# A change to a kernel

A Trainium2 kernel in raw Bass. Each change is traced through the code before it is run; then its result is given, and at the end why.

## The inputs

From the reference program:

~~~python
kernel_name = 'mk_xattn_ffn_d4_seqx_r8_7c3b1a'
~~~

The reference program's inputs, by name, type and shape:

~~~text
x: float32 [64, 64, 128]
ctx_1024: float32 [64, 64, 128]
itok_BxS2_0_2047: int32 [64, 64]
mask_Bx16xSxS2_ff0: float32 [64, 16, 64, 64]
mask_1x1xSxS2_ik1: int32 [1, 1, 64, 64]
L0_xattn_W_q: float32 [128, 256]
L0_xattn_W_k: float32 [128, 256]
L0_xattn_W_v: float32 [128, 128]
L0_xattn_W_o: float32 [128, 128]
L0_xattn_lambda_q1: float32 [16, 8]
L0_xattn_lambda_k1: float32 [16, 8]
L0_xattn_lambda_q2: float32 [16, 8]
L0_xattn_lambda_k2: float32 [16, 8]
L0_xattn_rms_scale: float32 [8]
L0_ffn_ln1_g: float32 [128]
L0_ffn_ln1_b: float32 [128]
L0_ffn_w1: float32 [512, 128]
L0_ffn_b1: float32 [512]
L0_ffn_ln2_g: float32 [512]
L0_ffn_ln2_b: float32 [512]
L0_ffn_w2: float32 [128, 512]
L0_ffn_b2: float32 [128]
L1_xattn_wq: float32 [128, 128]
L1_xattn_bq: float32 [128]
L1_xattn_wk: float32 [128, 128]
L1_xattn_bk: float32 [128]
L1_xattn_wv: float32 [128, 128]
L1_xattn_bv: float32 [128]
L1_xattn_wo: float32 [128, 128]
L1_xattn_bo: float32 [128]
L1_ffn_w_router: float32 [128, 8]
L1_ffn_w_up: float32 [7, 128, 512]
L1_ffn_w_gate: float32 [7, 128, 512]
L1_ffn_w_down: float32 [7, 512, 128]
L1_ffn_ws_up: float32 [128, 512]
L1_ffn_ws_gate: float32 [128, 512]
L1_ffn_ws_down: float32 [512, 128]
L2_xattn_Wq_w: float32 [128, 128]
L2_xattn_Wq_b: float32 [128]
L2_xattn_Wk_w: float32 [128, 128]
L2_xattn_Wk_b: float32 [128]
L2_xattn_Wv_w: float32 [128, 128]
L2_xattn_Wv_b: float32 [128]
L2_xattn_Wo_w: float32 [128, 128]
L2_xattn_Wo_b: float32 [128]
L2_ffn_Wr: float32 [128, 64]
L2_ffn_br: float32 [64]
L2_ffn_Wup: float32 [64, 128, 32]
L2_ffn_bup: float32 [64, 32]
L2_ffn_Wgate: float32 [64, 128, 32]
L2_ffn_bgate: float32 [64, 32]
L2_ffn_Wdown: float32 [64, 32, 128]
L2_ffn_bdown: float32 [64, 128]
L3_xattn_Wq: float32 [128, 128]
L3_xattn_bq: float32 [128]
L3_xattn_Wk: float32 [128, 128]
L3_xattn_bk: float32 [128]
L3_xattn_Wv: float32 [128, 128]
L3_xattn_bv: float32 [128]
L3_xattn_Wo: float32 [128, 128]
L3_xattn_bo: float32 [128]
L3_ffn_gate_w: float32 [64, 128]
L3_ffn_gate_bias: float32 [64]
L3_ffn_w_gate: float32 [64, 128, 64]
L3_ffn_w_up: float32 [64, 128, 64]
L3_ffn_w_down: float32 [64, 64, 128]
~~~

## The kernel

This version passes the check below. Parts that the changes do not touch are left out, as marked.

~~~python
from contextlib import ExitStack
import concourse.bass as bass
from concourse import mybir
ALU = mybir.AluOpType
ACT = mybir.ActivationFunctionType
AX = mybir.AxisListType
F32 = mybir.dt.float32
BF16 = mybir.dt.bfloat16
I32 = mybir.dt.int32
U32 = mybir.dt.uint32
P = 128
BATCH, SEQ, D = 64, 64, 128
TOK = BATCH * SEQ
NT = TOK // P
HEADS, DH = 16, 8
# ... lines 16 to 18 left out
class Memory:
    def __init__(self, nc, stack):
        self.nc, self.stack, self.part, self.sems = nc, stack, "", []
        sb = self.kept
# ... lines 23 to 25 left out
        self.ident = sb("ident", [P, P], F32)
        self.identb = sb("identb", [P, P], BF16)
# ... lines 28 to 34 left out
    def kept(self, name, shape, dt):
        return self.stack.enter_context(self.nc.sbuf_tensor("kept_" + name, shape, dt))
    def sem(self, name):
        self.sems.append(self.nc.alloc_semaphore(name=f"{self.part}_{name}"))
        return self.sems[-1]
# ... lines 40 to 44 left out
    def __init__(self, eng, sem, base=0):
        self.eng, self.sem, self.base, self.n = eng, sem, base, 0
# ... lines 47 to 50 left out
def wait_past(eng, sem, value):
    if not isinstance(value, int) or value > 0:
        eng.wait_ge(sem, value)
# ... lines 54 to 106 left out
def layer_norm(nc, m, part, to_xT=True, router=None, rows=None, also=None, measured=True):
    m.part = part
    with ExitStack() as own:
# ... lines 110 to 114 left out
        psT = own.enter_context(nc.psum_tensor(part + "psT", [P, 2, 512], F32))
# ... lines 116 to 125 left out
        groups = NT // 4
        with nc.Block() as block:
# ... lines 128 to 196 left out
            def _(pe):
                if not to_xT:
                    return
                def turn(g, u, n):
                    pe.wait_ge(hat_ready, g + 1)
                    wait_past(pe, hatT_taken, g - 1)
                    for j in range(4):
                        last = pe.transpose(psT[:, u, j * D:(j + 1) * D], xh[:, u, j, :], m.ident[:, :])
                    last.then_inc(hatT_ready, 1)
# ... lines 206 to 216 left out
HV = 16
LAMBDA_INIT = 0.8
WIDTH = 64
REGIONS = 8
def attention(nc, m, part, norm, wq, wk, wv, wo=None, bq=None, bk=None, bv=None, bo=None,
              keep_mask=None, add_mask=None, lams=None, Oall=None):
# ... lines 223 to 225 left out
    M = NT * CH
    VW = D // CH
    W = VW // (2 * REGIONS // 2)
    LS = 2 if diff else 1
    LP = LS + 1
    with ExitStack() as own:
        def sb(name, shape, dt=F32):
            return own.enter_context(nc.sbuf_tensor(f"{part}_{name}", shape, dt))
        def pb(name, shape, dt=F32):
            return own.enter_context(nc.psum_tensor(f"{part}_{name}", shape, dt))
        Wq, Wk, Wv = sb("Wq", [P, CH * P]), sb("Wk", [P, CH * P]), sb("Wv", [P, D])
        qmask = sb("qmask", [P, 2])
        cst = sb("cst", [P, 2, 2, 2, SEQ])
        QM = sb("QM", [P, 2, 2, 2, SEQ])
        KM = sb("KM", [P, 2, 2, 2, SEQ])
        RW = 2 * (W + 1)
        WIDE = max(RW, WIDTH)
        VZ = sb("VZ", [P, 2, REGIONS * RW + WIDE - RW])
# ... lines 244 to 246 left out
        mx, rs, spare = sb("mx", [P, HV]), sb("rs", [P, HV]), sb("spare", [P, 1])
        On = sb("On", [P, 2 * HV // 2, W])
        if diff:
# ... lines 250 to 252 left out
            Z = sb("Z", [P, 2, 2, 512])
            mx2 = sb("mx2", [P, 2, HV])
        else:
            Wo, OT = sb("Wo", [P, D]), sb("OT", [P, P])
            bqc, bkc, bvc = sb("bq", [P, 1]), sb("bk", [P, 1]), sb("bv", [P, 1])
            bvm, bias = sb("bvm", [P, P]), sb("bias", [P, D])
# ... lines 259 to 279 left out
        psS = pb("psS", [P, 4, 512])
        psT = pb("psT", [P, 2, 512])
        psP = pb("psP", [P, 512])
        psO = pb("psO", [P, 512])
# ... lines 284 to 286 left out
        chained, prepared = m.sem("chained"), m.sem("prepared")
        staged, carried, qk_done, qk_taken, v_done, v_taken = (m.sem(n) for n in (
            "staged", "carried", "qk_done", "qk_taken", "v_done", "v_taken"))
        scored, s_taken, shifted, exped, turned, pt_ready = (m.sem(n) for n in (
            "scored", "s_taken", "shifted", "exped", "turned", "pt_ready"))
        maxed, summed, inverted, normed, folded, ot_taken = (m.sem(n) for n in (
            "maxed", "summed", "inverted", "normed", "folded", "ot_taken"))
        biased, y_ready, x_added = m.sem("biased"), m.sem("y_ready"), m.sem("x_added")
        dots_ready, lam_exps, mask_in, half_in = m.sem("dots_ready"), m.sem("lam_exps"), *(
# ... lines 296 to 299 left out
        PERIOD = 4
        run = lambda eng, stages: pipelined(eng, M, stages, period=PERIOD)
        at_most = lambda v: min(v, M) if isinstance(v, int) else v
        def tile_of(s, n):
            return PERIOD // CH * n + s // CH
        with nc.Block() as block:
# ... lines 306 to 319 left out
            def _(pool):
# ... lines 321 to 324 left out
                def stage_ctx(i, s, n):
# ... lines 326 to 330 left out
                    if not diff:
                        mine = m.X[:, bass.ds(i, 1), :].rearrange("p a d -> p (a d)")
# ... lines 333 to 341 left out
            def _(pe):
# ... lines 343 to 347 left out
                def project_qk(i, s, n):
# ... lines 349 to 354 left out
                def project_v(i, s, n):
# ... lines 356 to 364 left out
                def score(i, s, n):
                    pe.wait_ge(qk_taken, i + 1)
                    for a in range(2):
                        wait_past(pe, s_free, 2 * i - 1 + a)
                        for g in (2 * a, 2 * a + 1):
                            rows = slice(32 * g, 32 * g + 32)
                            for b in range(2):
                                last = pe.matmul(psS[:, g, b * P:b * P + P], QM[rows, s % 2, b, :, :].rearrange("p h q -> p (h q)"),
                                                 KM[rows, s % 2, b, :, :].rearrange("p j k -> p (j k)"), start=True, stop=True)
                        last.then_inc(scored, 1)
                def turn(i, s, n):
                    for a in range(2):
                        pe.wait_ge(exped, 2 * i + a + 1)
                        wait_past(pe, pt_ready, 2 * i - 1 + a)
                        for r in range(4):
                            last = pe.transpose(psT[:, a, r * P:r * P + P], E[:, s % 2, a, r * P:r * P + P], m.ident[:, :])
                        last.then_inc(turned, 1)
                def weigh(i, s, n):
                    pe.wait_ge(pt_ready, 2 * i + 2)
                    pe.wait_ge(v_taken, i + 1)
# ... lines 385 to 389 left out
                def fold(i, s, n):
                    pe.wait_ge(normed, i + 1)
                    for b in range(2):
                        mine = On[:, 8 * b:8 * b + 8, :].rearrange("p r w -> p (r w)")
                        if diff:
                            last = pe.matmul(psO[64 * b:64 * b + 64, OTP], m.fold[:, :], mine, start=True, stop=True)
                        else:
                            last = pe.matmul(psO[:, SUMS + 64 * b:SUMS + 64 * b + 64], mine, m.fold[:, :], start=True, stop=True)
                    last.then_inc(folded, 1)
                def project_out(i, s, n):
                    pe.wait_ge(ot_taken, i + 1)
                    pe.matmul(psO[:, 0:D], OT[:, :], Wo[:, :], start=True, stop=True).then_inc(y_ready, 1)
                if diff:
                    run(pe, [(LS, score), (-2, fold), (LP, project_qk), (0, project_v), (0, turn), (-1, weigh)])
                else:
                    run(pe, [(LS, score), (LP, project_qk), (-2, fold), (0, project_v), (-2, project_out), (0, turn), (-1, weigh)])
            @block.scalar
            def _(act):
                if diff:
                    act.wait_ge(dots_ready, 1)
                    act.activation(lamv[:, 0, 0:HEADS], lamv[:, 1, 0:HEADS], ACT.Exp)
                    act.activation(lamv[:, 2, 0:HEADS], lamv[:, 3, 0:HEADS], ACT.Exp).then_inc(lam_exps, 1)
                def take_v(i, s, n):
                    act.wait_ge(v_done, i + 1)
                    act.wait_ge(qk_taken, at_most(i + LP + 1))
                    wait_past(act, summed, i - 1)
                    v = psP[:, 2 * P:2 * P + 2 * VW].rearrange("p (r j w) -> p r j w", r=REGIONS, w=W)
                    for j in range(2):
                        last = act.activation(regions(s % 2)[:, :, j, 0:W], v[:, :, j, :], ACT.Copy, scale=m.half_mask[:, j:j + 1])
                    last.then_inc(v_taken, 1)
                def exponent(i, s, n):
                    for a in range(2):
                        act.wait_ge(shifted, 2 * i + a + 1)
                        act.activation(E[:, s % 2, a, :], E[:, s % 2, a, :], ACT.Exp,
                                       scale=1.0 if diff else QK_SCALE).then_inc(exped, 1)
                def take_pt(i, s, n):
                    wait_past(act, summed, i - 1)
                    for a in range(2):
                        act.wait_ge(turned, 2 * i + a + 1)
                        act.activation(PT[:, s % 2, 4 * a:4 * a + 4, :].rearrange("p r q -> p (r q)"), psT[:, a, :], ACT.Copy).then_inc(pt_ready, 1)
                def take_o(i, s, n):
                    act.wait_ge(folded, i + 1)
                    if diff:
                        c = s % 2
                        act.activation(Oall[:, bass.ds(tile_of(s, n), 1), VW * c:VW * c + VW].rearrange("p a d -> p (a d)"), psO[:, OTP],
                                       ACT.Copy).then_inc(ot_taken, 1)
                        return
                    wait_past(act, y_ready, i)
                    act.activation(OT[:, :], psO[:, OTP], ACT.Copy).then_inc(ot_taken, 1)
                run(act, [(-2, take_o), (1, exponent), (0, take_pt), (0, take_v)])
            @block.vector
            def _(dve):
                chain = Chain(dve, chained)
                chain.link(dve.memset(VZ[:, :, :], 1.0))
# ... lines 444 to 447 left out
                if keep_mask is not None:
# ... lines 449 to 451 left out
                if keep_mask is not None:
                    chain.link(dve.tensor_scalar(drop[:, :], keep[:, :], 0, None, ALU.is_equal))
                if diff:
# ... lines 455 to 457 left out
                    for n in (0, 2):
                        last = dve.tensor_reduce(lamv[:, n + 1, 0:HEADS], l0[n].rearrange("p (h d) -> p h d", d=DH), AX.X, ALU.add)
                    last.then_inc(dots_ready, 1)
# ... lines 461 to 467 left out
                    dve.memset(rs[:, :], 0.0).then_inc(prepared, 2)
                else:
                    chain.link(dve.memset(bvm[:, :], 1.0))
                    dve.tensor_scalar(bvm[:, :], bvm[:, :], bvc[:, 0:1], None, ALU.mult).then_inc(prepared, 1)
                    dve.wait_ge(dots_ready, 1)
                    dve.tensor_tensor(bias[:, :], bias[:, :], psO[:, 0:D], ALU.add).then_inc(prepared, 1)
                def take_qk(i, s, n):
                    dve.wait_ge(qk_done, i + 1)
                    wait_past(dve, v_done, i - LP + 1)
                    wait_past(dve, scored, 2 * (i - 1))
                    for out, src, mask, bc in ((QM, psP[:, 0:P], qmask[:, :], 0 if diff else bqc), (KM, psP[:, P:2 * P], m.head_mask[:, 2:4], 0 if diff else bkc)):
# ... lines 479 to 484 left out
                    last.then_inc(qk_taken, 1)
                def add_masks(i, s, n):
                    dve.wait_ge(mask_in[s], 16 * n + 16)
                    wait_past(dve, shifted, 2 * (i - 1))
                    for a in range(2):
                        dve.wait_ge(scored, 2 * i + a + 1)
                        by_batch = lambda v: v.rearrange("p g (b w) -> p g b w", b=2)
                        dve.tensor_tensor(by_batch(Z[:, s % 2, a, :].rearrange("p (g w) -> p g w", g=2)), by_batch(psS[:, 2 * a:2 * a + 2, 0:256]),
                                          amask[:, s, :, 4 * a:4 * a + 4, :].rearrange("p b (g j) k -> p g b (j k)", j=2),
                                          ALU.add).then_inc(s_taken, 1)
                    for a in range(2):
                        dve.wait_ge(s_taken, 2 * i + a + 1)
                        dve.tensor_reduce(mx2[:, s % 2, 8 * a:8 * a + 8], Z[:, s % 2, a, :].rearrange("p (v k) -> p v k", k=SEQ),
                                          AX.X, ALU.max).then_inc(maxed, 1)
                def shift(i, s, n):
                    banks = [psS[:, 2 * a:2 * a + 2, 0:256].rearrange("p g (v k) -> p g v k", k=SEQ) for a in range(2)]
                    tops = [mx[:, 8 * a:8 * a + 8].rearrange("p (g v) -> p g v", g=2) for a in range(2)]
                    passes = 4 if keep_mask is not None else 2
                    if keep_mask is not None:
                        m3 = drop[:, :].unsqueeze(1).unsqueeze(1).broadcast_to([P, 2, 4, SEQ])
                        n3 = neg[:, :].unsqueeze(1).unsqueeze(1).broadcast_to([P, 2, 4, SEQ])
                        for a in range(2):
                            dve.wait_ge(scored, 2 * i + a + 1)
                            dve.memset(carrier[:, a:a + 1], 0.0)
                            dve.copy_predicated(banks[a], m3, n3).then_inc(maxed, 1)
                    for a in range(2):
                        if keep_mask is not None:
                            dve.wait_ge(maxed, passes * i + a + 1)
                        else:
                            dve.wait_ge(scored, 2 * i + a + 1)
                            wait_past(dve, shifted, 2 * i)
                        dve.tensor_reduce(tops[a], banks[a], AX.X, ALU.max).then_inc(maxed, 1)
                    for a in range(2):
                        dve.wait_ge(maxed, passes * i + passes - 1 + a)
                        wait_past(dve, turned, 2 * i - 3 + a)
                        last = dve.tensor_tensor(E[:, s % 2, a, :].rearrange("p (g v k) -> p g v k", g=2, k=SEQ), banks[a],
                                                 tops[a].unsqueeze(3).broadcast_to([P, 2, 4, SEQ]), ALU.subtract)
                        last.then_inc(shifted, 1)
                def norm(i, s, n):
# ... lines 524 to 527 left out
                    if diff:
                        dve.tensor_tensor(rs[:, :], rs[:, :], coef[:, s % 2, :, :].rearrange("p b r -> p (b r)"), ALU.mult).then_inc(inverted, 1)
                        dve.wait_ge(inverted, 2 * i + 2)
                        dve.tensor_tensor(On[:, :, :], O_[:, :, 0:W], rs[:, :].unsqueeze(2).broadcast_to([P, HV, W]), ALU.mult).then_inc(normed, 1)
                        return
                    dve.tensor_tensor(inv[:, :, :], rs[:, :].unsqueeze(2).broadcast_to([P, HV, 2]),
                                      m.half_mask[:, :].unsqueeze(1).broadcast_to([P, HV, 2]), ALU.mult).then_inc(inverted, 1)
                    dve.wait_ge(inverted, 2 * i + 2)
                    dve.tensor_tensor(On[:, :, :].rearrange("p r (h d) -> p r h d", d=DH), O_[:, :, 0:W].rearrange("p r (h d) -> p r h d", d=DH),
                                      inv[:, :, :].unsqueeze(3).broadcast_to([P, HV, 2, DH]), ALU.mult).then_inc(normed, 1)
                def residual(i, s, n):
                    dve.wait_ge(y_ready, i + 1)
                    dve.wait_ge(biased, i + 1)
                    dve.tensor_tensor(m.X[:, i, :], m.X[:, i, :], psO[:, 0:D], ALU.add).then_inc(x_added, 1)
                def measure(i, s, n):
                    dve.wait_ge(x_added, i + 1)
                    dve.bn_stats(m.stats[:, i, :], m.X[:, i, :])
                if diff:
                    run(dve, [(-2, norm), (LS, add_masks), (LP, take_qk)])
                else:
                    run(dve, [(-2, norm), (1, shift), (-2, residual), (LP, take_qk), (-3, measure)])
def attention_rows(nc, m, part, norm, wq, wk, wv, wo, bq, bk, bv, bo, keep_mask=None):
    m.part = part
    PAIRS = HEADS // 2
    PW = 2 * (DH + 1)
    OW = PAIRS * PW
    with ExitStack() as own:
        def sb(name, shape, dt=F32):
            return own.enter_context(nc.sbuf_tensor(f"{part}_{name}", shape, dt))
        def pb(name, shape, dt=F32):
            return own.enter_context(nc.psum_tensor(f"{part}_{name}", shape, dt))
        Wq, Wk, Wv, Wo = sb("Wq", [P, D]), sb("Wk", [P, D]), sb("Wv", [P, D]), sb("Wo", [P, D])
        bqc, bkc, bvc = sb("bq", [P, 1]), sb("bk", [P, 1]), sb("bv", [P, 1])
        bvm, bias = sb("bvm", [P, P]), sb("bias", [P, D])
        mask4 = sb("mask4", [P, 4])
        cst = sb("cst", [P, 2, 2, 2, SEQ])
        Q, K = sb("Q", [P, 2, P]), sb("K", [P, 2, P])
        KM = sb("KM", [P, 2, 4, P])
        VZ = sb("VZ", [P, 2 * PAIRS, 2, DH + 1])
        Z = sb("Z", [P, 2, 512])
        ET = sb("ET", [P, PAIRS, P])
        mx, rs = sb("mx", [P, HEADS]), sb("rs", [P, HEADS])
        On, OT = sb("On", [P, HEADS, DH]), sb("OT", [P, P])
# ... lines 571 to 577 stand in the diff
            sp.dma_start(Wq[:, :], wq).then_inc(loaded, 16)
            sp.dma_start(Wk[:, :], wk).then_inc(loaded, 16)
            sp.dma_start(Wv[:, :], wv).then_inc(loaded, 16)
            sp.dma_start(Wo[:, :], wo).then_inc(loaded, 16)
            for column, b in ((bqc, bq), (bkc, bk), (bvc, bv)):
                sp.dma_start(column[:, :], b.rearrange("(p a) -> p a", a=1)).then_inc(loaded, 16)
            sp.dma_start(bias[:, :], bo.partition_broadcast(P)).then_inc(loaded, 16)
            if keep_mask is not None:
                for h in range(2):
# ... lines 587 to 598 stand in the diff
        scored, maxed, shifted, turned, exped = (m.sem(n) for n in ("scored", "maxed", "shifted", "turned", "exped"))
        summed, inverted, normed, o_turned, o_taken = (m.sem(n) for n in ("summed", "inverted", "normed", "o_turned", "o_taken"))
        y_ready, x_added = m.sem("y_ready"), m.sem("x_added")
        LOADS = 16 * (8 + (2 if keep_mask is not None else 0))
        run = lambda eng, stages: pipelined(eng, NT, stages)
        at_most = lambda v: min(v, NT) if isinstance(v, int) else v
        with nc.Block() as block:
            @block.gpsimd
            def _(pool):
                pool.memset(spare[:, :], 0.0).then_inc(carried, 1)
                pool.wait_ge(carried, 1)
                pool.wait_ge(prepared, 2)
                pool.wait_ge(m.ctx_in, 16)
                def stage_ctx(i, s, n):
                    wait_past(pool, v_done, i - 1)
                    wait_past(pool, carried, i + 1)
                    pool.tensor_tensor(spare[:, :], spare[:, :], spare[:, :], ALU.add).then_inc(carried, 1)
                    tokens = m.ctxT[:, bass.ds(P * i, P)].rearrange("p (b k) -> p b k", b=2)
                    pool.tensor_copy(cst[:, s, :, :, :], tokens.unsqueeze(2).broadcast_to([P, 2, 2, SEQ])).then_inc(staged, 1)
                    mine = m.X[:, bass.ds(i, 1), :].rearrange("p a d -> p (a d)")
                    pool.tensor_tensor(mine, mine, bias[:, :], ALU.add).then_inc(biased, 1)
                def part_heads(i, s, n):
                    pool.wait_ge(qk_taken, 2 * i + 2)
                    wait_past(pool, scored, i - 1)
                    pool.tensor_tensor(KM[:, s, :, :], K[:, s, :].unsqueeze(1).broadcast_to([P, 4, P]),
                                       mask4[:, :].unsqueeze(2).broadcast_to([P, 4, P]), ALU.mult).then_inc(km_ready, 1)
                run(pool, [(1, stage_ctx), (1, part_heads)])
# ... lines 626 to 659 stand in the diff
                        wait_past(pe, exped, 2 * i - 1 + a)
                        for r in range(4):
                            last = pe.transpose(psT[:, a, r * P:r * P + P], Z[:, a, r * P:r * P + P], m.ident[:, :])
                        last.then_inc(turned, 1)
                    return half
# ... lines 665 to 684 stand in the diff
                def take_qk(i, s, n):
                    act.wait_ge(qk_done, i + 1)
                    wait_past(act, scored, i - 1)
                    act.activation(K[:, s, :], psP[:, P:2 * P], ACT.Identity, bias=bkc[:, 0:1]).then_inc(qk_taken, 1)
                    act.activation(Q[:, s, :], psP[:, 0:P], ACT.Identity, bias=bqc[:, 0:1]).then_inc(qk_taken, 1)
# ... lines 690 to 696 stand in the diff
                    def half(i, s, n):
                        act.wait_ge(turned, 2 * i + a + 1)
                        wait_past(act, summed, i)
                        act.activation(ET[:, 4 * a:4 * a + 4, :].rearrange("p r q -> p (r q)"), psT[:, a, :], ACT.Exp,
                                       scale=QK_SCALE).then_inc(exped, 1)
                    return half
# ... lines 703 to 710 stand in the diff
                chain.link(dve.memset(VZ[:, :, :, :], 0.0))
                for j in range(2):
                    dve.memset(VZ[64 * j:64 * j + 64, :, j, DH:DH + 1], 1.0)
                    dve.tensor_scalar(mask4[:, 2 * j:2 * j + 2], m.head_mask[:, 0:2], m.head_mask[:, 2 + j:3 + j], None, ALU.mult)
                chain.link(dve.memset(bvm[:, :], 1.0))
                dve.wait_ge(loaded, LOADS)
# ... lines 717 to 735 stand in the diff
                        dve.tensor_scalar(mx[:, :], mx[:, :], floor[:, 0:1], None, ALU.max).then_inc(maxed, 1)
                def shift(a):
# ... lines 738 to 745 stand in the diff
                            dve.tensor_tensor(out, scores(a), tops, ALU.subtract).then_inc(shifted, 1)
                    return half
                def weigh_down(i, s, n):
                    dve.wait_ge(summed, i + 1)
                    wait_past(dve, o_turned, i)
                    dve.reciprocal(rs[:, :], O_[:, :, DH]).then_inc(inverted, 1)
                    dve.wait_ge(inverted, i + 1)
                    dve.tensor_tensor(On[:, :, :], O_[:, :, 0:DH], rs[:, :].unsqueeze(2).broadcast_to([P, HEADS, DH]), ALU.mult).then_inc(normed, 1)
                def residual(i, s, n):
# ... lines 755 to 765 stand in the diff
        def sb(name, shape, dt=F32):
            return own.enter_context(nc.sbuf_tensor(f"{part}_{name}", shape, dt))
        Wo, sc = sb("Wo", [P, D]), sb("sc", [P, 1])
        sq, inv = sb("sq", [P, NT * D]), sb("inv", [P, NT * HEADS])
        On, OT = sb("On", [P, 2, HEADS, DH]), sb("OT", [P, 2, P])
        psT = own.enter_context(nc.psum_tensor(part + "_psT", [P, 2, 512], F32))
        psY = own.enter_context(nc.psum_tensor(part + "_psY", [P, 2, 512], F32))
        loaded, chained, ms_ready, rms_ready = m.sem("loaded"), m.sem("chained"), m.sem("ms_ready"), m.sem("rms_ready")
        normed, turned, ot_ready, y_ready, x_added = (m.sem(n) for n in ("normed", "turned", "ot_ready", "y_ready", "x_added"))
        wo_scaled = m.sem("wo_scaled")
        with nc.Block() as block:
            @block.sync
            def _(sp):
                sp.dma_start(Wo[:, :], wo).then_inc(loaded, 16)
                sp.dma_start(sc[:, :], rms_scale).then_inc(loaded, 16)
            @block.vector
            def _(dve):
                chain = Chain(dve, chained)
                flat = Oall[:, :, :].rearrange("p n d -> p (n d)")
                chain.link(dve.tensor_tensor(sq[:, :], flat, flat, ALU.mult))
                chain.link(dve.tensor_reduce(inv[:, :], sq[:, :].rearrange("p (n d) -> p n d", d=DH), AX.X, ALU.add))
                dve.tensor_scalar(inv[:, :], inv[:, :], 1.0 / DH, EPS, ALU.mult, ALU.add).then_inc(ms_ready, 1)
                dve.wait_ge(loaded, 32)
                dve.tensor_scalar(Wo[:, :], Wo[:, :], sc[:, 0:1], 1.0 - LAMBDA_INIT, ALU.mult, ALU.mult).then_inc(wo_scaled, 1)
                dve.wait_ge(rms_ready, 1)
                chain.link(dve.reciprocal(inv[:, :], sq[:, 0:NT * HEADS]))
                def norm(i, u, n=None):
                    wait_past(dve, turned, i - 1)
                    dve.tensor_tensor(On[:, u, :, :], Oall[:, bass.ds(i, 1), :].rearrange("p a (h w) -> p (a h) w", w=DH),
                                      inv[:, bass.ds(HEADS * i, HEADS)].unsqueeze(2).broadcast_to([P, HEADS, DH]),
                                      ALU.mult).then_inc(normed, 1)
                def measure(i):
                    dve.wait_ge(x_added, i + 1)
                    dve.bn_stats(m.stats[:, i, :], m.X[:, i, :])
                def residual(i, u, n=None):
                    dve.wait_ge(y_ready, i + 1)
                    dve.tensor_tensor(m.X[:, i, :], m.X[:, i, :], psY[:, u, 0:D], ALU.add).then_inc(x_added, 1)
                def step(i, u, n=None):
                    norm(i, u)
                    residual(i - 1, 1 - u)
                    if not isinstance(i, int) or i > 1:
                        measure(i - 2)
# ... lines 808 to 810 left out
                residual(NT - 1, 1)
                measure(NT - 2)
                measure(NT - 1)
            @block.scalar
            def _(act):
                act.wait_ge(ms_ready, 1)
                act.activation(sq[:, 0:NT * HEADS], inv[:, :], ACT.Sqrt).then_inc(rms_ready, 1)
                def take(i, u, n=None):
                    act.wait_ge(turned, i + 1)
                    wait_past(act, y_ready, i - 1)
                    act.activation(OT[:, u, :], psT[:, u, 0:P], ACT.Copy).then_inc(ot_ready, 1)
                peeled(act, NT, take)
            @block.tensor
            def _(pe):
                pe.wait_ge(wo_scaled, 1)
                def turn(i, u, n=None):
                    pe.wait_ge(normed, i + 1)
                    wait_past(pe, ot_ready, i - 1)
                    pe.transpose(psT[:, u, 0:P], On[:, u, :, :].rearrange("p h w -> p (h w)"), m.ident[:, :]).then_inc(turned, 1)
                def project(i, u, n=None):
                    pe.wait_ge(ot_ready, i + 1)
                    wait_past(pe, x_added, i - 1)
                    pe.matmul(psY[:, u, 0:D], OT[:, u, :], Wo[:, :], start=True, stop=True).then_inc(y_ready, 1)
                def step(i, u, n=None):
                    turn(i, u)
                    project(i - 1, 1 - u)
                turn(0, 0)
# ... lines 838 to 849 left out
def bit_ffn(nc, m, t):
    m.part = "bit"
    C = HID0 // P
    G = NT // 4
    with ExitStack() as own:
        def sb(name, shape, dt=F32):
            return own.enter_context(nc.sbuf_tensor(f"bit_{name}", shape, dt))
        def pb(name, shape, dt=F32):
            return own.enter_context(nc.psum_tensor(f"bit_{name}", shape, dt))
# ... lines 859 to 883 left out
        psT = pb("psT", [P, 2, 1024], BF16)
        psH = pb("psH", [P, 4, HID0])
        psY = pb("psY", [P, 2, 512])
# ... lines 887 to 891 left out
        n_ready, hq_ready, hq_turned, hqT_ready, down_ready, x_added = (m.sem(n) for n in (
            "n_ready", "hq_ready", "hq_turned", "hqT_ready", "down_ready", "x_added"))
        affined, rounded, xn_ready, x_affined = m.sem("affined"), m.sem("rounded"), m.sem("xn_ready"), m.sem("x_affined")
        PAIRS = NT // 2
        LOADS = 16 * 8
        with nc.Block() as block:
            @block.vector
            def _(dve):
# ... lines 900 to 911 left out
                chain.link(dve.tensor_scalar(wmean[:, :], psY[:, 0, 0:2], 1.0 / (HID0 * D), EPS, ALU.mult, ALU.max))
# ... lines 913 to 947 left out
                def bias(g, u, n):
# ... lines 949 to 953 left out
                def measure(g, u, n):
# ... lines 955 to 979 left out
                def residual(k, s, n):
# ... lines 981 to 1010 left out
            def _(act):
# ... lines 1012 to 1027 left out
                def normalise(k, s, n):
                    wait_past(act, hq_ready, k - 3)
                    for j in range(2):
                        last = act.activation(hn[:, s, j, :], H[:, bass.ds(2 * k + j, 1), :].rearrange("p a h -> p (a h)"), ACT.Identity,
                                              bias=shift2[:, bass.ds(2 * k + j, 1)], scale=rstd2[:, bass.ds(2 * k + j, 1)])
# ... lines 1033 to 1043 left out
            def _(pe):
# ... lines 1045 to 1053 left out
                def turn(g, u, n):
                    pe.wait_ge(xq_ready, g + 1)
                    wait_past(pe, xqT_ready, g - 1)
                    for j in range(4):
                        last = pe.transpose(psT[:, u, j * D:j * D + D], xq[:, u, j * D:j * D + D], m.identb[:, :])
                    last.then_inc(xq_turned, 1)
# ... lines 1060 to 1082 left out
BLOCKS = (TOK + EXP1 * (P - 1)) // P
def expert_ffn(nc, m, t):
    C, G = HID1 // P, NT // 4
# ... lines 1086 to 1088 left out
    with ExitStack() as own:
        def sb(name, shape, dt=F32):
            return own.enter_context(nc.sbuf_tensor(f"ex_{name}", shape, dt))
        def pb(name, shape, dt=F32):
            return own.enter_context(nc.psum_tensor(f"ex_{name}", shape, dt))
# ... lines 1094 to 1103 left out
        top, total, weight = sb("top", [P, NT]), sb("total", [P, NT]), sb("weight", [P, NT])
# ... lines 1105 to 1109 left out
        S = sb("S", [P, NT, D])
        idx = sb("idx", [P, 4], I32)
        row = sb("row", [P, 4, D])
# ... lines 1113 to 1126 left out
        psX, psY = pb("psX", [P, 512]), pb("psY", [P, 512])
# ... lines 1128 to 1277 left out
        h_turned, ht_ready, y_ready, y_taken = (m.sem(n) for n in ("h_turned", "ht_ready", "y_ready", "y_taken"))
        run = lambda eng, stages: pipelined(eng, BLOCKS, stages, period=4)
        with nc.Block() as block:
# ... lines 1281 to 1292 left out
            def _(pe):
                def turn(b, s, n):
                    pe.wait_ge(x_in[s], 16 * n + 16)
                    wait_past(pe, gt_ready, b)
                    pe.transpose(psX[:, 0:P], row[:, s, :], m.ident[:, :]).then_inc(turned, 1)
# ... lines 1298 to 1347 left out
        asked, gathered, carried, combined, x_added = m.sem("asked"), [m.sem(f"gathered{s}") for s in range(4)], *(
            m.sem(n) for n in ("carried", "combined", "x_added"))
        LATE = range(UNITS, G * C)
        with nc.Block() as block:
# ... lines 1352 to 1375 left out
            def _(dve):
# ... lines 1377 to 1382 left out
                def combine(i, s, n):
                    dve.wait_ge(gathered[s % 4], 16 * (2 * n + s // 4) + 16)
                    dve.wait_ge(s_written, 2 * n + s // 4 + 1)
                    mine = S[:, bass.ds(i, 1), :].rearrange("p a d -> p (a d)")
                    dve.scalar_tensor_tensor(mine, row[:, s % 4, :], weight[:, bass.ds(i, 1)], mine, ALU.mult, ALU.add).then_inc(combined, 1)
                def residual(i, s, n):
                    dve.wait_ge(combined, i + 1)
                    mine = m.X[:, bass.ds(i, 1), :]
                    dve.tensor_tensor(mine, mine, S[:, bass.ds(i, 1), :], ALU.add).then_inc(x_added, 1)
                def measure(i, s, n):
# ... lines 1393 to 1400 left out
def sort_levels():
    run = 2
# ... lines 1403 to 1419 left out
        last = dve.tensor_tensor(o[:, :, way, :, 1 - way, :], a, b, ALU.min)
    return last
def grouped_ffn(nc, m, t):
    C = EXP2 * HID2 // P
    EC = EXP2 // C
    with ExitStack() as own:
        def sb(name, shape, dt=F32, on=own):
            return on.enter_context(nc.sbuf_tensor(f"gr_{name}", shape, dt))
        def pb(name, shape, dt=F32, on=own):
            return on.enter_context(nc.psum_tensor(f"gr_{name}", shape, dt))
# ... lines 1430 to 1433 left out
        SOME = EXP2 // 2
        pick = sb("pick", [3 * SOME, SOME, HID2], BF16)
        with ExitStack() as routing:
            S = sb("S", [P, NT, EXP2], on=routing)
# ... lines 1438 to 1444 left out
            top, total = sb("top", [P, NT], on=routing), sb("total", [P, NT], on=routing)
# ... lines 1446 to 1463 left out
            psV = pb("psV", [P, 4, 512], on=routing)
            psC = pb("psC", [P, 512], on=routing)
            psR = pb("psR", [P, 512], on=routing)
            chained, shifted, exped, s_ready, turned, v_taken, swapped, swap_in = (m.sem(n) for n in (
# ... lines 1468 to 1474 left out
            more, cand, flag = (sb(n, [P, TRIED], I32, on=routing) for n in ("more", "cand", "flag"))
# ... lines 1476 to 1617 left out
        with ExitStack() as second:
# ... lines 1619 to 1625 left out
            psY = pb("psY", [P, 4, D], on=second)
            chained, part_ready, fs_in, parts_in = (m.sem(n) for n in ("chained", "part_ready", "fs_in", "parts_in"))
            staged, up_ready, silued, gated, h_ready, down_done, x_added = (m.sem(n) for n in (
                "staged", "up_ready", "silued", "gated", "h_ready", "down_done", "x_added"))
            run = lambda eng, stages: pipelined(eng, NT // 4 * C, stages, period=C)
            with nc.Block() as block:
                @block.sync
                def _(sp):
# ... lines 1634 to 1636 left out
                    for n in range(3):
                        sp.wait_ge(part_ready, n + 1)
                        for hf in range(2):
                            for k in range(2):
                                rows = slice(EXP2 * hf + SOME * k, EXP2 * hf + SOME * k + SOME)
# ... lines 1642 to 1650 left out
                def _(dve):
# ... lines 1652 to 1669 left out
                    def residual(q, s, g):
# ... lines 1671 to 1674 left out
                    def measure(q, s, g):
# ... lines 1676 to 1709 left out
ROW = D + EXP3
ACCS = 2
FAR = -1e30
def capacity_ffn(nc, m, t):
    GE = EXP3 // GROUPS3
    rows = nc.dram_tensor("cap_rows", (TOK + P, ROW), F32, kind="Internal").ap()
    accs = [nc.dram_tensor(f"cap_acc{n}", (TOK + P, D), F32, kind="Internal").ap() for n in range(ACCS)]
    tiles_of = lambda table: table[0:TOK, :].rearrange("(n p) d -> n p d", p=P)
    with ExitStack() as own:
        def sb(name, shape, dt=F32, on=own):
            return on.enter_context(nc.sbuf_tensor(f"cap_{name}", shape, dt))
        def pb(name, shape, dt=F32, on=own):
            return on.enter_context(nc.psum_tensor(f"cap_{name}", shape, dt))
# ... lines 1723 to 1726 left out
        with ExitStack() as first:
# ... lines 1728 to 1731 left out
            bias, tri = sb("bias", [P, EXP3], on=first), sb("tri", [P, GROUPS3, GROUPS3], on=first)
            hi, lo, a = (sb(n, [P, NT, GROUPS3, GE // 2], on=first) for n in ("hi", "lo", "a"))
            gt, eq = (sb(n, [P, NT, GROUPS3, GROUPS3], on=first) for n in ("gt", "eq"))
            score, pen = sb("score", [P, NT, GROUPS3], on=first), sb("pen", [P, NT, GROUPS3], on=first)
            st, rp, t8 = sb("st", [P, 4, EXP3], on=first), sb("rp", [P, 4, EXP3], on=first), sb("t8", [P, 4, 8], on=first)
            M = sb("M", [P, EXP3, NT], on=first)
# ... lines 1738 to 1871 left out
        with ExitStack() as second:
# ... lines 1873 to 1880 left out
            Y = sb("Y", [P, 4, D], on=second)
            psQ, psT, psU, psY = (pb(n, [P, 2, 512], on=second) for n in ("psQ", "psT", "psU", "psY"))
            slots_in, prepared, picked, found, chained, turned, gt_ready, up_ready, silued, h_ready, down_ready, y_ready = (m.sem(n) for n in (
# ... lines 1884 to 1887 left out
            run = lambda eng, stages: pipelined(eng, EXP3, stages, period=8)
# ... lines 1889 to 1966 left out
                    def turn(e, s, n):
                        pe.wait_ge(gx_in[s % 4], 16 * turn_of(s, n) + 16)
                        wait_past(pe, gt_ready, e - 1)
                        pe.transpose(psT[:, s % 2, 0:P], GX[:, s % 4, 0:D], m.ident[:, :]).then_inc(turned, 1)
# ... lines 1971 to 1982 left out
        with ExitStack() as third:
            PARTS = 4
            S = sb("sums", [P, ACCS, NT, D], on=third)
            in_ = [m.sem(f"in{q}") for q in range(PARTS)]
            x_added, stored = m.sem("x_added"), m.sem("stored")
# ... lines 1988 to 2010 left out
def program(nc, t):
    with ExitStack() as stack:
        m = Memory(nc, stack)
        load_all(nc, m, t)
        with nc.sbuf_tensor("kept_Oall", [P, NT, D], F32) as Oall:
# ... lines 2016 to 2073 left out
~~~

## The check

Each version is built for the chip and then run in the instruction-level simulator with its race detector on. The run must end, and the outputs must be finite and agree with the reference within bounds. A version can fail by a data race, a semaphore race, a deadlock, NaN or inf, wrong values, a read of memory that it has not written, or a refusal by the build. The simulator fills memory that was never written with NaN and refuses most reads of bytes that still belong to an earlier tile.

## Change 1, to the kernel above

~~~diff
--- before.py
+++ after.py
@@ -571,7 +571,7 @@
         spare = sb("spare", [P, 1])
         if keep_mask is not None:
             keep, dropped = sb("keep", [P, SEQ], I32), sb("dropped", [P, SEQ])
-            far = sb("far", [P, 4, SEQ], BF16)
+            far = sb("far", [P, 8, SEQ], BF16)
             some, floor = sb("some", [P, 1]), sb("floor", [P, 2])
         loaded = m.sem("loaded")
         def loads(sp):
@@ -587,12 +587,15 @@
                     sp.dma_start(keep[64 * h:64 * h + 64, :], keep_mask[0, 0]).then_inc(loaded, 16)
         layer_norm(nc, m, norm, also=loads)
         m.part = part
-        psS = pb("psS", [P, 4, 512])
+        psS = pb("psS", [P, 2, 512])
         psT = pb("psT", [P, 2, 512])
         psP = pb("psP", [P, 512])
+        psV = pb("psV", [P, 512])
         psO = pb("psO", [P, 512])
+        psY = pb("psY", [P, 512])
         O_ = psO[:, 0:OW].rearrange("p (h w) -> p h w", w=DH + 1)
-        TURNED, Y = slice(256, 384), slice(384, 512)
+        TURNED, Y = slice(0, P), slice(P, 2 * P)
+        pair_of = lambda a, r: 2 * (a + 2 * (r // 2)) + r % 2
         chained, prepared, dots_ready = m.sem("chained"), m.sem("prepared"), m.sem("dots_ready")
         staged, carried, biased, km_ready = (m.sem(n) for n in ("staged", "carried", "biased", "km_ready"))
         qk_done, qk_taken, v_done, v_taken = (m.sem(n) for n in ("qk_done", "qk_taken", "v_done", "v_taken"))
@@ -626,34 +629,39 @@
             @block.tensor
             def _(pe):
                 pe.wait_ge(prepared, 1)
-                pe.matmul(psO[:, Y], bvm[:, :], Wo[:, :], start=True, stop=True).then_inc(dots_ready, 1)
+                pe.matmul(psY[:, Y], bvm[:, :], Wo[:, :], start=True, stop=True).then_inc(dots_ready, 1)
                 pe.wait_ge(prepared, 2)
                 pe.wait_ge(m.ctx_in, 16)
                 def project_qk(i, s, n):
-                    wait_past(pe, v_taken, 2 * (i - 1))
                     wait_past(pe, qk_taken, 2 * i)
                     pe.matmul(psP[:, 0:P], Wq[:, :], m.xT[:, bass.ds(P * i, P)], start=True, stop=True)
                     pe.matmul(psP[:, P:2 * P], Wk[:, :], m.ctxT[:, bass.ds(P * i, P)], start=True, stop=True).then_inc(qk_done, 1)
                 def project_v(i, s, n):
                     pe.wait_ge(staged, i + 1)
-                    pe.wait_ge(qk_taken, 2 * at_most(i + 2))
+                    wait_past(pe, v_taken, 2 * i)
                     for b in range(2):
-                        last = pe.matmul(psP[:, 256 + b * P:256 + b * P + P], cst[:, s, b, :, :].rearrange("p t k -> p (t k)"),
+                        last = pe.matmul(psV[:, b * P:b * P + P], cst[:, s, b, :, :].rearrange("p t k -> p (t k)"),
                                          Wv[:, :], start=True, stop=True)
                     last.then_inc(v_done, 1)
-                def score(i, s, n):
+                def scores_of(groups, s):
+                    for b in range(2):
+                        rows = slice(64 * b, 64 * b + 64)
+                        for g in groups:
+                            chans = slice(32 * g, 32 * g + 32)
+                            last = pe.matmul(psS[rows, g % 2, g // 2 * 256:g // 2 * 256 + 256], Q[chans, s, rows], KM[chans, s, :, rows],
+                                             start=keep_mask is None, stop=True)
+                    return last
+                def score_low(i, s, n):
                     pe.wait_ge(km_ready, i + 1)
                     wait_past(pe, shifted, 2 * i)
                     if keep_mask is not None:
-                        for g in range(4):
-                            pe.matmul(psS[:, g, 0:256], m.identb[:, :], far[:, :, :].rearrange("p v k -> p (v k)"), start=True, stop=False)
-                    for b in range(2):
-                        rows = slice(64 * b, 64 * b + 64)
-                        for g in range(4):
-                            chans = slice(32 * g, 32 * g + 32)
-                            last = pe.matmul(psS[rows, g, 0:256], Q[chans, s, rows], KM[chans, s, :, rows],
-                                             start=keep_mask is None, stop=True)
-                    last.then_inc(scored, 1)
+                        for a in range(2):
+                            pe.matmul(psS[:, a, :], m.identb[:, :], far[:, :, :].rearrange("p v k -> p (v k)"), start=True, stop=False)
+                    scores_of((0, 1), s)
+                    if isinstance(i, int) and i < 3:
+                        pe.matmul(psY[:, Y], m.ident[:, :], m.ident[:, :], start=True, stop=True)
+                def score_high(i, s, n):
+                    scores_of((2, 3), s).then_inc(scored, 1)
                 def turn(a):
                     def half(i, s, n):
                         pe.wait_ge(shifted, 2 * i + a + 1)
@@ -665,20 +673,23 @@
                 def weigh(i, s, n):
                     pe.wait_ge(exped, 2 * i + 2)
                     pe.wait_ge(v_taken, 2 * i + 2)
-                    wait_past(pe, x_added, i)
-                    for r in range(PAIRS):
-                        for b in range(2):
-                            rows = slice(64 * b, 64 * b + 64)
-                            last = pe.matmul(psO[rows, r * PW:r * PW + PW], ET[:, r, rows],
-                                             VZ[:, PAIRS * b + r, :, :].rearrange("p j w -> p (j w)"), start=True, stop=True)
+                    wait_past(pe, normed, i)
+                    for a in range(2):
+                        for r in range(4):
+                            t = pair_of(a, r)
+                            for b in range(2):
+                                rows = slice(64 * b, 64 * b + 64)
+                                last = pe.matmul(psO[rows, t * PW:t * PW + PW], ET[:, 4 * a + r, rows],
+                                                 VZ[:, PAIRS * b + t, :, :].rearrange("p j w -> p (j w)"), start=True, stop=True)
                     last.then_inc(summed, 1)
                 def turn_o(i, s, n):
                     pe.wait_ge(normed, i + 1)
-                    pe.transpose(psO[:, TURNED], On[:, :, :].rearrange("p h d -> p (h d)"), m.ident[:, :]).then_inc(o_turned, 1)
+                    wait_past(pe, x_added, i)
+                    pe.transpose(psY[:, TURNED], On[:, :, :].rearrange("p h d -> p (h d)"), m.ident[:, :]).then_inc(o_turned, 1)
                 def project_out(i, s, n):
                     pe.wait_ge(o_taken, i + 1)
-                    pe.matmul(psO[:, Y], OT[:, :], Wo[:, :], start=True, stop=True).then_inc(y_ready, 1)
-                run(pe, [(-1, weigh), (0, turn(0)), (-1, turn_o), (0, project_v), (1, score), (-1, project_out), (0, turn(1)), (2, project_qk)])
+                    pe.matmul(psY[:, Y], OT[:, :], Wo[:, :], start=True, stop=True).then_inc(y_ready, 1)
+                run(pe, [(-1, weigh), (0, turn(0)), (1, score_low), (-2, project_out), (1, score_high), (0, turn(1)), (-1, turn_o), (2, project_qk), (1, project_v)])
             @block.scalar
             def _(act):
                 act.wait_ge(prepared, 2)
@@ -690,7 +701,7 @@
                 def take_v(i, s, n):
                     act.wait_ge(v_done, i + 1)
                     wait_past(act, summed, i)
-                    v = psP[:, 256:512].rearrange("p (r j d) -> p r j d", j=2, d=DH)
+                    v = psV[:, 0:256].rearrange("p (r j d) -> p r j d", j=2, d=DH)
                     for j in range(2):
                         act.activation(VZ[:, :, j, 0:DH], v[:, :, j, :], ACT.Copy, scale=m.half_mask[:, j:j + 1]).then_inc(v_taken, 1)
                 def exponent(a):
@@ -703,8 +714,8 @@
                 def take_o(i, s, n):
                     act.wait_ge(o_turned, i + 1)
                     wait_past(act, y_ready, i)
-                    act.activation(OT[:, :], psO[:, TURNED], ACT.Copy).then_inc(o_taken, 1)
-                run(act, [(1, take_qk), (-1, take_o), (0, exponent(0)), (0, take_v), (0, exponent(1))])
+                    act.activation(OT[:, :], psY[:, TURNED], ACT.Copy).then_inc(o_taken, 1)
+                run(act, [(-2, take_o), (1, take_qk), (0, take_v), (0, exponent(0)), (0, exponent(1))])
             @block.vector
             def _(dve):
                 chain = Chain(dve, chained)
@@ -717,19 +728,19 @@
                 if keep_mask is not None:
                     chain.link(dve.tensor_scalar(dropped[:, :], keep[:, :], 0, None, ALU.is_equal))
                     chain.link(dve.tensor_reduce(some[:, :], dropped[:, :], AX.X, ALU.max))
-                    dve.tensor_scalar(far[:, :, :], dropped[:, :].unsqueeze(1).broadcast_to([P, 4, SEQ]), -2.0 ** 96, None, ALU.mult)
+                    dve.tensor_scalar(far[:, :, :], dropped[:, :].unsqueeze(1).broadcast_to([P, 8, SEQ]), -2.0 ** 96, None, ALU.mult)
                     dve.tensor_scalar(floor[:, 1:2], some[:, :], -1e6 / QK_SCALE, None, ALU.mult)
                     chain.link(dve.tensor_scalar(floor[:, 0:1], some[:, :], 1.0, 3e38, ALU.subtract, ALU.mult))
                     chain.link(dve.tensor_tensor(floor[:, 0:1], floor[:, 0:1], floor[:, 1:2], ALU.add))
                 dve.tensor_scalar(bvm[:, :], bvm[:, :], bvc[:, 0:1], None, ALU.mult).then_inc(prepared, 1)
                 dve.wait_ge(dots_ready, 1)
-                dve.tensor_tensor(bias[:, :], bias[:, :], psO[:, Y], ALU.add).then_inc(prepared, 1)
-                scores = lambda a: psS[:, 2 * a:2 * a + 2, 0:256].rearrange("p g (v k) -> p g v k", k=SEQ)
+                dve.tensor_tensor(bias[:, :], bias[:, :], psY[:, Y], ALU.add).then_inc(prepared, 1)
+                scores = lambda a: psS[:, a, :].rearrange("p (v k) -> p v k", k=SEQ)
                 STEPS = 2 if keep_mask is not None else 1
                 def top(i, s, n):
                     dve.wait_ge(scored, i + 1)
                     wait_past(dve, shifted, 2 * i)
-                    dve.tensor_reduce(mx[:, :].rearrange("p (g v) -> p g v", v=4), psS[:, :, 0:256].rearrange("p g (v k) -> p g v k", k=SEQ),
+                    dve.tensor_reduce(mx[:, :].rearrange("p (a v) -> p a v", a=2), psS[:, :, :].rearrange("p a (v k) -> p a v k", k=SEQ),
                                       AX.X, ALU.max).then_inc(maxed, 1)
                     if keep_mask is not None:
                         dve.wait_ge(maxed, 2 * i + 1)
@@ -738,8 +749,8 @@
                     def half(i, s, n):
                         dve.wait_ge(maxed, STEPS * (i + 1))
                         wait_past(dve, turned, 2 * i - 1 + a)
-                        out = Z[:, a, :].rearrange("p (g v k) -> p g v k", g=2, k=SEQ)
-                        tops = mx[:, 8 * a:8 * a + 8].rearrange("p (g v) -> p g v", v=4).unsqueeze(3).broadcast_to([P, 2, 4, SEQ])
+                        out = Z[:, a, :].rearrange("p (v k) -> p v k", k=SEQ)
+                        tops = mx[:, 8 * a:8 * a + 8].unsqueeze(2).broadcast_to([P, 8, SEQ])
                         if keep_mask is not None:
                             dve.scalar_tensor_tensor(out, scores(a), floor[:, 0:1], tops, ALU.max, ALU.subtract).then_inc(shifted, 1)
                         else:
@@ -755,11 +766,11 @@
                     dve.wait_ge(y_ready, i + 1)
                     dve.wait_ge(biased, i + 1)
                     mine = m.X[:, bass.ds(i, 1), :].rearrange("p a d -> p (a d)")
-                    dve.tensor_tensor(mine, mine, psO[:, Y], ALU.add).then_inc(x_added, 1)
+                    dve.tensor_tensor(mine, mine, psY[:, Y], ALU.add).then_inc(x_added, 1)
                 def measure(i, s, n):
                     dve.wait_ge(x_added, i + 1)
                     dve.bn_stats(m.stats[:, bass.ds(i, 1), :].rearrange("p a w -> p (a w)"), m.X[:, bass.ds(i, 1), :].rearrange("p a d -> p (a d)"))
-                run(dve, [(0, top), (0, shift(0)), (-1, weigh_down), (0, shift(1)), (-1, residual), (-2, measure)])
+                run(dve, [(0, top), (0, shift(0)), (0, shift(1)), (-1, weigh_down), (-3, measure), (-2, residual)])
 def differential_out(nc, m, part, Oall, wo, rms_scale):
     m.part = part
     with ExitStack() as own:
~~~

### Trace

Step 1. The hunks in order.
- `far` grows from `[P, 4, SEQ]` to `[P, 8, SEQ]` BF16.
- PSUM: `psS` drops to 2 banks, `psV` and `psY` are added at one bank each, `TURNED, Y` become columns 0:128 and 128:256, and `pair_of` is new.
- PE setup: the bias product goes to `psY[:, Y]`.
- `project_qk` loses its `v_taken` wait. `project_v` writes `psV`, waits `v_taken` 2i, and loses its `qk_taken` wait.
- `score` splits into `score_low` (groups 0, 1) and `score_high` (groups 2, 3), with an extra identity matmul into `psY[:, Y]` for integer i < 3.
- `weigh` waits `normed` instead of `x_added` and renames pairs. `turn_o` and `project_out` use `psY`, and `turn_o` waits `x_added`. The PE stage list is reordered.
- ACT: `take_v` reads `psV`, `take_o` reads `psY`, list reordered.
- DVE: `far`, bias, `scores`, `top` and `shift` get new views, `residual` reads `psY`, list reordered.

Step 2. PSUM space. The old count is 4+2+1+1 = 8 banks. The new count is psS 2, psT 2, psP 1, psV 1, psO 1, psY 1 = 8. `far` grows by 4*64*2 = 512 bytes per partition, a small amount. `layer_norm` runs before these `pb` calls in its own stack, as before.

Step 3. Layout of scores. `psS[rows, g % 2, g // 2 * 256 ...]` puts group 0 in bank 0 columns 0:256, group 2 in bank 0 columns 256:512, group 1 in bank 1 low, group 3 in bank 1 high. A group holds 4 heads of 64 keys, which is pairs 2g and 2g+1. `turn(a)` transposes 128 columns at r, so g = a + 2*(r//2) and the pair is 2g + r%2. `pair_of(0, r)` gives 0, 1, 4, 5 and `pair_of(1, r)` gives 2, 3, 6, 7. All eight pairs occur once, and `ET[:, 4 * a + r, rows]` meets `VZ[:, PAIRS * b + t]` and output column `t * PW`. `mx` is now ordered by (a, v); `top` writes it so and `shift` reads `mx[:, 8 * a:8 * a + 8]` against `psS[:, a, :]`. The views agree: [P, 8, 64] on every operand.

Step 4. Accumulation with a mask. `far` is 8*64 = 512 columns, one full bank, which is the matmul limit. It is written with `start=True, stop=False` in both banks, setting every bit; the scores then use `start=False` and add. Does the identity matmul or `project_out` between low and high clear these bits? Their `start=True` acts on the psY bank alone. Without a mask each score matmul has `start=True`; the later clear for group 2 removes group 0's bits in bank 0, not its data, and nothing adds afterwards. Both cases hold.

Step 5. Row tiles. Groups 0..3 sit at channels 32g, so they are different row tiles. The Trainium skill's PSUM page warns that writes from different row tiles into one bank and quadrant at the same time collide. Within `score_low` group 0 uses only bank 0 and group 1 only bank 1, for both b. Within `score_high` group 2 uses bank 0 and group 3 bank 1. The danger is group 0 against group 2, and likewise group 1 against group 3. At trip k the list gives `score_low(k+1)`, `project_out(k-2)`, `score_high(k+1)`. `project_out` contracts over all 128 rows, so it takes every row tile and stands between them. For which scores is it absent? `project_out(0)` falls at trip 2 beside score 3. Scores 0, 1, 2 at trips -1, 0, 1 have none, and `if isinstance(i, int) and i < 3:` supplies a full-row matmul there. The last score, 31 at trip 30, has `project_out(28)`. The code of `pipelined` is left out; a loop in which every PE stage is valid can start at trip 2, where scores begin at 3, so the integer test covers the peeled trips. Before `score_low` stands `turn(0)` or a projection, also full row.

Step 6. Does the identity matmul overwrite something live in psY? The DVE bias read increments `prepared` to 2, and PE does `pe.wait_ge(prepared, 2)` first. The last such matmul is at trip 1, in `score_low(2)`; `turn_o(0)` comes later in that trip and `project_out(0)` at trip 2. Thus no reader has data there yet, and ACT or DVE is not on the bank. `m.ident` is F32 [P, P], legal as both operands.

Step 7. psY in steady state. `turn_o(i)` writes columns 0:128 after `x_added` >= i, meaning residual i-1 is complete. `take_o(i)` reads after `o_turned` i+1. `project_out(i)` writes after `o_taken` i+1. `residual(i)` reads after `y_ready` i+1, then raises `x_added` to i+1, releasing `turn_o(i+1)`. The bank passes from PE to ACT to PE to DVE, each by a semaphore. OT is protected by `wait_past(act, y_ready, i)`.

Step 8. The other banks.
- psO holds only `O_` now. `weigh(i)` waits `normed` i, incremented by the last of the two DVE reads of `weigh_down(i-1)`; the removed `x_added` wait protected Y, which has gone.
- psP: `project_qk` waits `qk_taken` 2i, both ACT reads. psV: `wait_past(pe, v_taken, 2 * i)`, both ACT copies. The removed cross waits guarded sharing that no longer exists.
- psS: `score_low(i)` waits `shifted` 2i, and `top(i)` waits `scored` i+1, raised by `score_high`'s last matmul. Matmuls complete in program order, so low is covered.
- psT and Z keep their waits: `exped` 2i-1+a and `turned` 2i-1+a.

Step 9. SBUF reuse under the new order. ET and VZ are single; both ACT writers wait `summed` i. Q and K at `s` wait `scored` i-1, the score of two turns back. KM is the same on Pool. cst waits `v_done` i-1. `On` waits `o_turned` i. X is read in `measure` after `x_added`. No reader lost its guard.

Step 10. Deadlock at a middle trip, k = 10. PE: `weigh(9)` needs `exped` 20 and `v_taken` 20, made in ACT trip 9 from PE trip 9's `turn(1)` and trip 8's `project_v(9)`. `turn(0)(10)` needs shift of 10, which needs `scored` 11 from PE trip 9. `score_low(11)` needs `km_ready` 12, thus `take_qk(11)` in ACT trip 10, behind `take_o(8)`, which needs `turn_o(8)` from PE trip 9. `project_out(8)` needs that `take_o(8)`. `turn_o(9)` needs `normed` 10, from `weigh(9)` earlier in this trip, and `x_added` 9, from `residual(8)`, last in DVE trip 10, fed by `project_out(8)` earlier on PE. DVE's `measure(7)` ahead of it needs `residual(7)`, trip 9. `project_qk(12)` needs `qk_taken` 24 from `take_qk(11)`. `project_v(11)` needs `v_taken` 22 from `take_v(10)`, whose `v_done` 11 comes from PE trip 9.

Correction to one figure: `project_v(9)` stands at trip 8 and `project_v(10)` at trip 9, consistent with the offset of 1. No wait points forward into a cycle.

Step 11. Ends. Trip -2 issues `project_qk(0)`; trip -1 scores 0 after `take_qk(0)` and `part_heads(0)`, then `project_v(0)` after `stage_ctx(0)`, which needs no `v_done`. At the tail `project_out(31)` is at trip 33, `residual(31)` at 33, `measure(31)` at 34, each after its producer.

Step 12. Weighing. No fault follows from the printed lines. The riskiest new access is group 2's or 3's write into the bank of group 0 or 1 from another row tile; `(-2, project_out)` between the halves closes it, and the `i < 3` identity matmul closes the first three. What remains is the unseen peeling in `pipelined`. The forecast is that the version passes.

Verdict before the run: it passes the check (chance of passing: 86 in 100).

### Result

The version failed with a data race.

~~~text
PsumBankConflict: PSUM bank conflict (core 0): PE WRITE(at1_psS) and the earlier PE WRITE(at1_psS) both use PSUM bank 0, partitions 0-31, and nothing orders them: the earlier instruction is PE instruction #2383 and engine PE is only synchronized with PE instructions through #2380. PSUM collision: two Tensor Engine matmuls from different row tiles (stationary operands at SBUF partitions 0 and 64, tiling mode 32x64) write the same PSUM bank quadrant (partitions 0-63 and 0-63) without ordering. The PE array runs different row tiles of one tiling mode concurrently; on trn2 this is NRT error 1004 (PSUM_COLLISION) at 4 or more fp32 columns per matmul and silently wrong sums at 1-2 columns.
Prior Instruction I-4733 :  PE Matmult out=[dt.float32@at1_psS_set:[[1024, 64], [1, 256]]] in=[dt.float32@at1_KM_set:[[1024, 32], [128, 4], [1, 64]], dt.float32@at1_Q_set:[[256, 32], [1, 64]]] start_tensor_calc=False stop_tensor_calc=True tile_size=(32, 64) tile_position=(0, 0) 
Current Instruction I-4738 :  PE Matmult out=[dt.float32@at1_psS_set+256:[[1024, 64], [1, 256]]] in=[dt.float32@at1_KM_set+65536:[[1024, 32], [128, 4], [1, 64]], dt.float32@at1_Q_set+16384:[[256, 32], [1, 64]]] start_tensor_calc=False stop_tensor_calc=True tile_size=(32, 64) tile_position=(64, 0) 
~~~

## Trying a fix

The message names two masked score writes to psS bank 0, partitions 0-31: stationary partitions 0 and 64, groups 0 and 2, b = 0. The change's `g % 2` puts both groups in one bank. PE knows completion only through #2380. Two `far` matmuls before group 0 make that likely `project_qk(0)`, known through `km_ready`: score 0. From I-4733 to I-4738 there is room for four low scores and one more instruction, likely the `i < 3` identity matmul. It supplies no ordering, so neither would `project_out` later, contrary to step 5. A repair that keeps the two banks can make group 2 and 3 wait for completion of 0 and 1. A semaphore on the last low matmul does so in every turn, and replaces the identity. Each half's own two groups use different banks.

~~~diff
--- before.py
+++ after.py
@@ -601,4 +601,5 @@
         qk_done, qk_taken, v_done, v_taken = (m.sem(n) for n in ("qk_done", "qk_taken", "v_done", "v_taken"))
         scored, maxed, shifted, turned, exped = (m.sem(n) for n in ("scored", "maxed", "shifted", "turned", "exped"))
+        low_scored = m.sem("low_scored")
         summed, inverted, normed, o_turned, o_taken = (m.sem(n) for n in ("summed", "inverted", "normed", "o_turned", "o_taken"))
         y_ready, x_added = m.sem("y_ready"), m.sem("x_added")
@@ -658,8 +659,7 @@
                         for a in range(2):
                             pe.matmul(psS[:, a, :], m.identb[:, :], far[:, :, :].rearrange("p v k -> p (v k)"), start=True, stop=False)
-                    scores_of((0, 1), s)
-                    if isinstance(i, int) and i < 3:
-                        pe.matmul(psY[:, Y], m.ident[:, :], m.ident[:, :], start=True, stop=True)
+                    scores_of((0, 1), s).then_inc(low_scored, 1)
                 def score_high(i, s, n):
+                    pe.wait_ge(low_scored, i + 1)
                     scores_of((2, 3), s).then_inc(scored, 1)
                 def turn(a):
~~~

The wait for `low_scored` at i + 1 orders all four low matmuls before `score_high(i)`, because matmuls complete in program order. The next low increment follows that wait on PE, and the wait's producer is earlier on PE, so neither a semaphore race nor a deadlock follows. One semaphore is added, to an unseen total. A fault hidden behind the first conflict is the other risk. PSUM use stays at 8 banks. A pass is likely. Chance of passing: 86 in 100.

The patched version stopped with an error in the simulator.

~~~text
RuntimeError: I-4738: start=False matmul into at1_psS outside an open accumulation group in that PSUM bank (none started, already stopped, or the data belongs to another group): missing start=True?
~~~

### A second try, on top of the first

The first fault is gone: I-4738, again the first matmul of `score_high`, no longer draws the bank conflict, and I-4737 is likely the new wait. Another fault, hidden by it, now shows. With a mask, the two `far` matmuls open one accumulation group per bank, 512 columns wide. `scores_of` then writes groups 0 and 1 with `start=False, stop=True`, once per partition half, which closes banks 0 and 1. Group 2 arrives in bank 0 with `start=False` and finds the group already stopped; group 3 would meet the same in bank 1. Before the change each group had its own bank, so one stop each was right. The repair keeps masked low scores open and lets groups 2 and 3 stop. Unmasked scores each start and stop their own group, so they keep both flags.

~~~diff
--- before.py
+++ after.py
@@ -651,5 +651,5 @@
                             chans = slice(32 * g, 32 * g + 32)
                             last = pe.matmul(psS[rows, g % 2, g // 2 * 256:g // 2 * 256 + 256], Q[chans, s, rows], KM[chans, s, :, rows],
-                                             start=keep_mask is None, stop=True)
+                                             start=keep_mask is None, stop=keep_mask is None or g > 1)
                     return last
                 def score_low(i, s, n):
~~~

With a mask, each bank now has one start from `far`, two low writes that leave it open and two high writes that stop it, one per partition half. DVE reads only after `scored`, raised behind the last high matmul. Unmasked calls issue the same flags as before. No wait, semaphore or byte is added. The remaining risk is a further fault in code that the run had not reached, since both stops came at score 0. Chance of passing: 88 in 100.

The patched version passed the check.

The runs confirm both mends together: the completion wait ended the bank conflict, and deferring the masked stop ended the refused matmul. The wait orders the two halves, which cures the reported race. The stop edit only meets the simulator's own rule, since that flag has no observable effect on the chip. The patched version was not run on a chip. It gives up any overlap of high scores with low ones still running, and the identity matmuls. The two-bank layout stays. That the stops came "at score 0" is inferred from instruction numbers, not printed by either message.

## Why change 1 failed

The deciding rule comes from the first message and the Trainium skill's PSUM page: different row tiles may not write one bank and quadrant at once, and software must synchronize them. Before the change `psS[rows, g, 0:256]` gave each group its own bank.

The simulator adds a second rule for these score matmuls: one with `start=False` needs an accumulation group still open in its bank, so the stop belongs on the last writes there. The PSUM page says that the flag of the last matmul has no observable effect on hardware.

Whether the first fault would harm a chip is unclear. Colliding row tiles raise error 1004 there, but whether a full-row matmul between them keeps them apart is not settled by these runs. Not run on a chip.

The trace in hindsight. Step 5 found the exact danger, group 0 against group 2, then closed it with "it takes every row tile and stands between them". It assumed that a full-row matmul in between counts as synchronization. The PSUM page puts synchronization on software, and the TensorE page describes back-to-back matmuls whose drain and fill overlap.

The printed code shows no semaphore wait between `scores_of((0, 1), s)` and `scores_of((2, 3), s)` other than `project_out`'s `pe.wait_ge(o_taken, i + 1)`, which follows an earlier transpose and not the low scores. That was enough to leave the pair open. Step 12 repeated the closure.

Step 5's remark about `turn(0)` before `score_low` rests on the same ground; what protects that place is `wait_past(pe, shifted, 2 * i)`, which follows `scored`.

Step 4 followed the start flags and the written-bits but not the stop flags. With a mask, `stop=True` in the low half closes the group that `far` opened in each bank, before the high half adds to it. So "Both cases hold" is false of the masked case under the check, although its reasoning about the written-bits is sound.

To carry over. When a change packs matmuls from different row tiles of one tiling mode into one PSUM bank and quadrant, look for an explicit drain between them or a semaphore wait that shows the earlier matmuls complete, on the last of them or on a later PE matmul, since matmuls complete in program order; an unrelated matmul placed between them is not an order that the checker accepts. Then check that an accumulation group, as the simulator follows it, stays open until the last matmul that adds to it.
